# A change to a kernel

A Trainium2 kernel in raw Bass. Each change is traced through the code before it is run; then its result is given, and at the end why.

## The inputs

From the reference program:

~~~python
kernel_name = 'mk_vit_tower_cls_d1_tok_img512_r4_ab0b83'
~~~

The reference program's inputs, by name, type and shape:

~~~text
x: float32 [64, 3, 224, 224]
cls_tok: float32 [1, 1, 128]
L0_tok_conv_w: float32 [768, 128]
L0_tok_conv_b: float32 [128]
L0_tok_cls_token: float32 [1, 1, 128]
L0_tok_pos_embed: float32 [1, 197, 128]
L0_tok_ln1_w: float32 [4, 128]
L0_tok_ln1_b: float32 [4, 128]
L0_tok_qkv_w: float32 [4, 128, 384]
L0_tok_qkv_b: float32 [4, 384]
L0_tok_proj_w: float32 [4, 128, 128]
L0_tok_proj_b: float32 [4, 128]
L0_tok_ln2_w: float32 [4, 128]
L0_tok_ln2_b: float32 [4, 128]
L0_tok_fc1_w: float32 [4, 128, 256]
L0_tok_fc1_b: float32 [4, 256]
L0_tok_fc2_w: float32 [4, 256, 128]
L0_tok_fc2_b: float32 [4, 128]
L0_tok_norm_w: float32 [128]
L0_tok_norm_b: float32 [128]
L0_attn_Wq: float32 [128, 128]
L0_attn_Wk: float32 [128, 128]
L0_attn_Wv: float32 [128, 128]
L0_attn_Wo: float32 [128, 128]
L0_attn_pW1: float32 [64, 1]
L0_attn_pb1: float32 [64]
L0_attn_pW2: float32 [1, 64]
L0_attn_pb2: float32 [1]
L0_ffn_Wq: float32 [128, 1024]
L0_ffn_bq: float32 [1024]
L0_ffn_keys: float32 [8, 2, 64, 64]
L0_ffn_w_down: float32 [4096, 128]
L0_ffn_w_up: float32 [4096, 128]
~~~

## The kernel

This version passes the check below. Parts that the changes do not touch are left out, as marked.

~~~python
from contextlib import ExitStack
import concourse.bass as bass
from concourse import mybir
ALU = mybir.AluOpType
ACT = mybir.ActivationFunctionType
AX = mybir.AxisListType
F32 = mybir.dt.float32
DIM = 128
HEADS = 8
HD = DIM // HEADS
HID = 256
PATCHES = 196
TOK = PATCHES + 1
C = 99
W = 2 * C
# ... lines 16 to 24 left out
NW = 1544
class Count:
    made = []
    def __init__(self, sem, per):
        self.sem, self.per = sem, per
        Count.made.append(self)
    def after(self, it, k):
        return it * self.per + (k + 1)
# ... lines 33 to 39 left out
def build_tower(nc, ctx, B, DEPTH, x_in, base_in, convw_in, layer_in, h, ident):
    NG = B // G
    sb = lambda name, shape: ctx.enter_context(nc.sbuf_tensor(name, shape, F32))
    sem = lambda name: ctx.enter_context(nc.semaphore(name))
# ... lines 44 to 86 left out
    with ExitStack() as c2:
        sb = lambda name, shape, dt=F32: c2.enter_context(nc.sbuf_tensor(name, shape, dt))
        wts = sb("wts", [128, 2, NW])
        identb = sb("identb", [128, 128], BF16)
# ... lines 91 to 97 left out
        rest = sb("rest", [128, 2, 2, W])
# ... lines 99 to 111 left out
        bank = lambda name, p=128: c2.enter_context(nc.psum_tensor(name, [p, 512], F32))
        S = c2.enter_context(nc.psum_tensor("S", [C, 2, 512], F32))
        ST = c2.enter_context(nc.psum_tensor("ST", [C, 2, 512], F32))
        AV = bank("AV")
        WK = [bank(f"WK{i}") for i in range(3)]
# ... lines 117 to 186 left out
        filled = sem("filled")
# ... lines 188 to 201 left out
        def upto(eng, semaphore, count):
            if count > 0:
                eng.wait_ge(semaphore, count)
# ... lines 205 to 222 left out
        flat = lambda t: t.rearrange("p a b -> p (a b)")
# ... lines 224 to 262 left out
        def _(pe):
# ... lines 264 to 302 left out
            def attend(n, j, half):
# ... lines 304 to 307 left out
                for kc in range(2):
                    keys = C if kc == 0 else TOK - C
                    for g in range(4):
                        hd = 4 * half + g
# ... lines 312 to 390 left out
        def _(act):
            A = nc.scalar
            def exps(n, j, p):
                upto(act, st_ready, 4 * number(n, j) + p + 1)
                if p == 0:
                    upto(act, av_half, number(n, j))
                if p == 2:
                    upto(act, av_ready, number(n, j))
                A.activation(probs[:, p].rearrange("p h k w -> p h (k w)"), ST[:, :, 0:2 * W], ACT.Exp,
                             scale=float(HD) ** -0.5).then_inc(st_taken, 1)
# ... lines 401 to 452 left out
        def _(dve):
# ... lines 454 to 472 left out
            def split(n, k):
# ... lines 474 to 478 left out
                part = lambda i: flat(parts[:, t, i, 2 * a:2 * a + 2, :])
# ... lines 480 to 495 left out
            def maximum(n, j, p):
                upto(dve, s_ready, 4 * number(n, j) + p + 1)
                V.tensor_reduce(negmax[:, j, :, 2 * p:2 * p + 2].rearrange("p q h -> p h q"),
                                S[:, :, 0:2 * W].rearrange("p h (q k) -> p h q k", q=2)[:, :, :, 0:TOK],
                                axis=AX.X, op=ALU.max, negate=True).then_inc(s_taken, 1)
# ... lines 501 to 515 left out
            V.memset(vaug[:, :, :, :, :, 0:HD + 1], 1.0).then_inc(filled, 1)
            V.memset(vaug[:, :, :, :, :, HD + 1:32], 0.0).then_inc(filled, 1)
            V.tensor_copy(identb[:], ident[:]).then_inc(filled, 1)
            dve.wait_ge(filled, 6)
# ... lines 520 to 550 left out
        def _(pool):
            P = nc.gpsimd
            def deviations(n, norm):
                upto(pool, mv_done[norm], n + 1)
                P.tensor_scalar(rstd[:, norm], mv[:, norm, :, :, 1], EPS, None, ALU.add).then_inc(veps_done[norm], 1)
                upto(pool, veps_done[norm], n + 1)
                P.tensor_tensor(rstd[:, norm], rstd[:, norm], neghalf[:], ALU.pow).then_inc(rstd_done[norm], 1)
            def add_bias(n, norm):
# ... lines 559 to 563 left out
                P.tensor_tensor(hp, hp, w(n, col, col + 128, C).rearrange("p (n d) -> p n d", n=1)
                                .to_broadcast([C, 2 * G, DIM]), ALU.add).then_inc(bias_added[norm], 1)
            def split_max(n, j):
# ... lines 567 to 569 left out
                P.tensor_copy(mparts[:, j, :, 0], m).then_inc(msplit, 1)
                pool.wait_ge(msplit, done + 1)
                P.tensor_tensor(mrest[:, 0], m, mparts[:, j, :, 0], ALU.subtract).then_inc(msplit, 1)
                pool.wait_ge(msplit, done + 2)
                P.tensor_copy(mparts[:, j, :, 1], mrest[:, 0]).then_inc(msplit, 1)
                pool.wait_ge(msplit, done + 3)
                P.tensor_tensor(mrest[:, 1], mrest[:, 0], mparts[:, j, :, 1], ALU.subtract).then_inc(msplit, 1)
                pool.wait_ge(msplit, done + 4)
                P.tensor_copy(mparts[:, j, :, 2], mrest[:, 1]).then_inc(msplit, 1)
            P.memset(neghalf[:], -0.5).then_inc(filled, 1)
            P.memset(rstd[:], 0.0).then_inc(filled, 1)
            pool.wait_ge(filled, 6)
# ... lines 582 to 591 left out
def build_norm(nc, B, normw_in, cls_in, h):
    with ExitStack() as ctx:
        sb = lambda name, shape: ctx.enter_context(nc.sbuf_tensor(name, shape, F32))
        sem = lambda name: ctx.enter_context(nc.semaphore(name))
# ... lines 596 to 601 left out
        loaded, spare, filled, cls_stored = sem("norm_loaded"), sem("n_spare"), sem("n_filled"), sem("cls_stored")
# ... lines 603 to 618 left out
        def _(dve):
            def statistics(it, img):
# ... lines 621 to 624 left out
                dve.sem_inc(spare, 1)
# ... lines 626 to 631 left out
            with dve.Fori(0, B // G) as it:
# ... lines 633 to 641 left out
                nc.vector.tensor_tensor(z[:, 1].rearrange("p j c d -> p (j c) d"), z[:, 0].rearrange("p j c d -> p (j c) d"),
                                        row(0), ALU.mult).then_inc(scaled.sem, 1)
                dve.wait_ge(scaled.sem, scaled.after(it, 1))
                nc.vector.tensor_tensor(h[:, bass.ds(it * G, G), :, :].rearrange("p j c d -> p (j c) d"),
                                        z[:, 1].rearrange("p j c d -> p (j c) d"), row(1), ALU.add).then_inc(shifted.sem, 1)
                dve.wait_ge(shifted.sem, shifted.after(it, 1))
                dve.sem_inc(spare, 1)
        @block.gpsimd
        def _(pool):
            nc.gpsimd.memset(neghalf[:], -0.5).then_inc(filled, 1)
            pool.wait_ge(filled, 1)
            with pool.Fori(0, B // G + 1) as it:
                pool.wait_ge(mv_done.sem, mv_done.after(it, 1))
                pool.sem_inc(spare, 1)
                nc.gpsimd.tensor_scalar(rstd[:], mv[:, :, :, 1], EPS, None, ALU.add).then_inc(veps_done.sem, 1)
# ... lines 657 to 662 left out
SEG = 2 * HEADS
ROWS = HEADS * W
AT = -(-ROWS // 128)
AU = -(-AT // 2)
def build_attention(nc, B, attw_in, h, ident, tokens):
# ... lines 668 to 671 left out
    with ExitStack() as ctx:
        sb = lambda name, shape: ctx.enter_context(nc.sbuf_tensor(name, shape, F32))
        sem = lambda name: ctx.enter_context(nc.semaphore(name))
# ... lines 675 to 687 left out
        left = sb("a_left", [128, 2, AT, W])
        total = sb("a_total", [128, 2, AT])
        top = sb("a_top", [128, AT, 24])
# ... lines 691 to 703 left out
        loaded, spare, filled = sem("a_loaded"), sem("a_spare"), sem("a_filled")
# ... lines 705 to 738 left out
        def upto(eng, count, n, k):
            eng.wait_ge(count.sem, count.after(n, k))
        @block.sync
        def _(sp):
            sp.dma_start(wts[:], attw_in).then_inc(loaded, 16)
            first = 2 + C
            for n in range(B):
# ... lines 746 to 749 left out
                for slot, row in ((C - 2, 1), (C - 1, 0)):
                    sp.dma_start(to[row:row + 1, :], h[slot:slot + 1, n, 1, :]).then_inc(tokens_stored, 16)
# ... lines 752 to 823 left out
        def _(act):
            def normalise(n, img):
                upto(act, shift_done, n, 1)
                act.sem_inc(spare, 1)
# ... lines 828 to 831 left out
            def front(n, par):
                upto(act, z_turned, n, 1)
                upto(act, v_ready, n, 0)
                nc.scalar.copy(zT[:], z_ps).then_inc(zT_done.sem, 1)
# ... lines 836 to 840 left out
                nc.scalar.copy(kT[:], k_ps).then_inc(k_taken.sem, 1)
# ... lines 842 to 849 left out
            def values(n, par):
                upto(act, v_ready, n, 1)
                nc.scalar.copy(v[:, par, :, 0:DIM], v_ps.rearrange("p (n d) -> p n d", d=DIM)).then_inc(v_taken.sem, 1)
            def back(n):
# ... lines 854 to 861 left out
                act.sem_inc(spare, 1)
                nc.scalar.copy(oT[:].rearrange("p k w -> p (k w)"), OT[:, 0:2 * W]).then_inc(oT_taken.sem, 1)
            act.wait_ge(loaded, 16)
            act.wait_ge(filled, 6)
# ... lines 866 to 870 left out
            with steps(act) as it:
                for k in range(UNROLL):
# ... lines 873 to 876 left out
                    act.sem_inc(spare, 1)
# ... lines 878 to 881 left out
        def _(dve):
# ... lines 883 to 887 left out
            def statistics(n):
                upto(dve, stats_done, n, 2)
                upto(dve, shift_done, n, 0)
                dve.sem_inc(spare, 1)
# ... lines 892 to 894 left out
            def find(n, src, r):
                for half in range(2):
                    if r:
                        upto(dve, cleared, n, 2 * r - 1 + half)
                    dve.sem_inc(spare, 1)
# ... lines 900 to 907 left out
            def both_halves(n, par, src, r):
                for half in range(2):
                    upto(dve, found, n, 2 * r + 1 + half)
                    dve.sem_inc(spare, 1)
                    take_out(n, par, src, r, halves[half], half)
            def pick(n, par, next_img, first=False):
# ... lines 914 to 924 left out
                dve.sem_inc(spare, 1)
                V.memset(top[:, :, TOPK:24], 0.0).then_inc(blanked.sem, 1)
                V.tensor_reduce(small[:, 0:1, :].rearrange("p o s -> p (o s)"), top[:, :, 0:TOPK], axis=AX.X, op=ALU.add
                                ).then_inc(coef_done.sem, 1)
                V.tensor_scalar(small[:, 1, :], total[:, par, :], 1e-8, 1e-8, ALU.add, ALU.mult).then_inc(coef_done.sem, 1)
                statistics(n + 2)
                upto(dve, blanked, n, 1)
                dve.sem_inc(spare, 1)
                take_out(n, par, left[:, par], 2, halves[0][:3])
                upto(dve, coef_done, n, 2)
                V.tensor_tensor(small[:, 2, :], small[:, 0, :], small[:, 1, :], ALU.add).then_inc(coef_done.sem, 1)
                take_out(n, par, left[:, par], 2, halves[0][3:], 0)
                upto(dve, coef_done, n, 3)
                V.reciprocal(small[:, 3, :], small[:, 2, :]).then_inc(coef_done.sem, 1)
                take_out(n, par, left[:, par], 2, halves[1], 1)
            V.memset(v[:], 0.0).then_inc(filled, 1)
            V.memset(mag[:, :, AT - 1, :], 0.0).then_inc(filled, 1)
            V.memset(left[:, :, AT - 1, :], 0.0).then_inc(filled, 1)
            V.memset(total[:, :, AT - 1:AT], 0.0).then_inc(filled, 1)
            V.memset(top[:, AT - 1, :], 0.0).then_inc(filled, 1)
            dve.wait_ge(filled, 6)
# ... lines 946 to 949 left out
            with steps(dve) as it:
                for k in range(UNROLL):
# ... lines 952 to 955 left out
                    V.tensor_tensor(hp, hp, PR[:, 0:2 * DIM], ALU.add).then_inc(added.sem, 1)
                    upto(dve, added, n, 1)
                    dve.sem_inc(spare, 1)
        @block.gpsimd
        def _(pool):
            def deviations(n):
                upto(pool, mv_done, n, 1)
                upto(pool, z_done, n, 0)
                pool.sem_inc(spare, 1)
                nc.gpsimd.tensor_scalar(nmean[:], mv[:, :, 0], -1.0, None, ALU.mult).then_inc(nmean_done.sem, 1)
                nc.gpsimd.tensor_scalar(rstd[:], mv[:, :, 1], EPS, None, ALU.add).then_inc(veps_done.sem, 1)
# ... lines 967 to 970 left out
                nc.gpsimd.tensor_tensor(shift[:], nmean[:], rstd[:], ALU.mult).then_inc(shift_done.sem, 1)
            def weigh(n, par):
                upto(pool, coef_done, n, 4)
                upto(pool, cleared, n, 6)
                pool.sem_inc(spare, 1)
                nc.gpsimd.tensor_tensor(wgt[:], mag[:, par], left[:, par], ALU.subtract).then_inc(kept.sem, 1)
                upto(pool, kept, n, 1)
                nc.gpsimd.tensor_tensor(wgt[:], wgt[:], small[:, 3:4, :].rearrange("p o s -> p s o").to_broadcast([128, AT, W]),
                                        ALU.mult).then_inc(scaled.sem, 1)
            nc.gpsimd.memset(neghalf[:], -0.5).then_inc(filled, 1)
            pool.wait_ge(filled, 6)
# ... lines 982 to 984 left out
            weigh(0, 0)
            with steps(pool) as it:
                for k in range(UNROLL):
# ... lines 988 to 990 left out
                    weigh(n + 1, 1 - par)
FK = 64
TK = 8
NP = 32
TP = 128
STEP = 2 * TP
TG = 32
TL = 2
TURN = 4
# ... lines 1000 to 1006 stand in the diff
    R = SEG * TK
    T = B * W
# ... lines 1009 to 1012 left out
    with ExitStack() as ctx:
        sb = lambda name, shape, dt=F32: ctx.enter_context(nc.sbuf_tensor(name, shape, dt))
        sem = lambda name: ctx.enter_context(nc.semaphore(name))
        bank = lambda name: ctx.enter_context(nc.psum_tensor(name, [128, 512], F32))
        wd = sb("f_wd", [DIM, NP, 128])
        wu = sb("f_wu", [128, NP, DIM])
        wc = sb("f_wc", [128, 2 * HEADS * FK])
        bias = sb("f_bias", [3, 2 * HEADS * FK], BF16)
        ones = sb("f_ones", [3, TP], BF16)
        iota = sb("f_iota", [128, 128, TL], BF16)
# ... lines 1023 to 1028 left out
        shift = sb("f_shift", [TP, 2])
        neghalf = sb("f_neghalf", [TP, 2])
        z = sb("f_z", [TP, 2, DIM])
# ... lines 1032 to 1057 stand in the diff
        AA = [[bank(f"f_AA{s}{c}") for c in range(2)] for s in range(2)]
        OT = bank("f_OT")
        loaded, big_loaded, spare, filled = sem("f_loaded"), sem("f_big_loaded"), sem("f_spare"), sem("f_filled")
        comp_ready, comp_taken = sem("f_comp_ready"), sem("f_comp_taken")
# ... lines 1062 to 1068 stand in the diff
        veps_done = Count(sem("f_veps_done"), 1)
        rstd_done = Count(sem("f_rstd_done"), 1)
        shift_done = Count(sem("f_shift_done"), 1)
        z_done = Count(sem("f_z_done"), 1)
        z_turned = Count(sem("f_z_turned"), 1)
        z_taken = Count(sem("f_z_taken"), 1)
        s_ready = Count(sem("f_s_ready"), 4)
        s_taken = Count(sem("f_s_taken"), 4)
        cols_done = Count(sem("f_cols_done"), 1)
        idx_ready = Count(sem("f_idx_ready"), 1)
        idx_taken = Count(sem("f_idx_taken"), 1)
        diff_done = Count(sem("f_diff_done"), 1)
        exp_done = Count(sem("f_exp_done"), 1)
        inner_ready = Count(sem("f_inner_ready"), NP // 2)
        inner_taken = Count(sem("f_inner_taken"), NP // 2)
        hot_done = Count(sem("f_hot_done"), GROUPS)
        hotc_done = Count(sem("f_hotc_done"), GROUPS)
        hotp_done = Count(sem("f_hotp_done"), GROUPS)
        aa_ready = [Count(sem(f"f_aa_ready{i}"), UNITS // 2) for i in range(2)]
        aa_taken = [Count(sem(f"f_aa_taken{i}"), UNITS // 2) for i in range(2)]
# ... lines 1089 to 1091 left out
        def upto(eng, count, it, k):
            eng.wait_ge(count.sem, count.after(it, k))
# ... lines 1094 to 1103 left out
        with ExitStack() as c2:
# ... lines 1105 to 1127 left out
            def _(pe):
# ... lines 1129 to 1134 left out
                for n in range(2):
                    for s in range(8):
                        mm = nc.tensor.matmul(AA[0][n][:, s * FK:s * FK + FK], bt[:, 8 * n + s, :], kt[:, 8 * n + s, :],
# ... lines 1138 to 1140 left out
            def _(dve):
# ... lines 1142 to 1145 left out
                    nc.vector.tensor_copy(dst[:, (n % 2) * 512:(n % 2) * 512 + 512], src[:]).then_inc(comp_taken, 1)
                dve.wait_ge(big_loaded, 48)
                nc.vector.tensor_copy(iota[:], numbers[:].rearrange("p (i o) -> p i o", o=1).to_broadcast([128, 128, TL])
# ... lines 1149 to 1156 stand in the diff
                nc.vector.tensor_tensor(brest[:, 0], bc[:], bparts[:, 0], ALU.subtract).then_inc(split, 1)
                dve.wait_ge(split, 2)
                nc.vector.tensor_copy(bparts[:, 1], brest[:, 0]).then_inc(split, 1)
                dve.wait_ge(split, 3)
                nc.vector.tensor_tensor(brest[:, 1], brest[:, 0], bparts[:, 1], ALU.subtract).then_inc(split, 1)
# ... lines 1162 to 1164 left out
        hot = sb("f_hot", [128, 2, TG // TL, 128, TL], BF16)
        act_in = sb("f_act", [128, 2, NP, STEP])
        hotp = sb("f_hotp", [128, 2, TG // TL, 3, NP, TL], BF16)
# ... lines 1168 to 1194 left out
                sp.wait_ge(stored[p], 16 * (NS // 2))
        @block.tensor
# ... lines 1197 to 1203 stand in the diff
                for c in range(2):
                    mm = nc.tensor.transpose(WK[:, c * TP:c * TP + TP], z[:, c, :], ident[:])
                mm.then_inc(z_turned.sem, 1)
            def scores(fr, par, k):
# ... lines 1208 to 1211 left out
                nc.tensor.matmul(WK[:], zT[:, par, c * TP:c * TP + TP], wc[:, 512 * f:512 * f + 512], start=True, stop=False)
                nc.tensor.matmul(WK[:], ones[:], bias[:, 512 * f:512 * f + 512], start=False, stop=True).then_inc(s_ready.sem, 1)
# ... lines 1214 to 1221 stand in the diff
                    if k >= 2:
                        upto(pe, inner_taken, fr, k - 1)
# ... lines 1224 to 1230 left out
            def weights(n, u):
                g, slot = u // 2, u % 2
                upto(pe, hot_done, n, g + 1)
                upto(pe, aa_taken[slot], n, u // 2)
                for t in range(UNIT):
                    tt = slot * UNIT + t
                    for pt in range(3):
                        for c in range(2):
                            mm = nc.tensor.matmul(AA[slot][c][:, t * NP:t * NP + NP], hot[64 * c:64 * c + 64, g % 2, tt // TL, :, tt % TL],
                                                  hotp[64 * c:64 * c + 64, g % 2, tt // TL, pt, :, tt % TL],
                                                  start=(pt == 0), stop=(pt == 2))
                mm.then_inc(aa_ready[slot].sem, 1)
            def project(n, par, c):
                if c == 0:
                    for i in range(2):
                        upto(pe, aa_taken[i], n, aa_taken[i].per)
# ... lines 1247 to 1253 left out
            for fr in range(2):
                turn_z(fr)
# ... lines 1256 to 1263 stand in the diff
                    weights(n, u)
                    if has2:
                        if u == 2:
# ... lines 1267 to 1274 stand in the diff
            project(NS - 1, (NS - 1) % 2, 1)
        @block.scalar
        def _(act):
            def normalise(fr, par):
                upto(act, shift_done, fr, 1)
                act.sem_inc(spare, 1)
# ... lines 1281 to 1284 left out
            def copy_z(fr, par):
                upto(act, z_turned, fr, 1)
                nc.scalar.copy(zT[:, par, :], WK[:, 0:STEP]).then_inc(z_taken.sem, 1)
            def copy_scores(fr, par, k):
                c, f = k // 2, k % 2
                upto(act, s_ready, fr, k + 1)
                nc.scalar.copy(sc[:, par, c, 4 * f:4 * f + 4].rearrange("p h s k -> p (h s k)"), WK[:]).then_inc(s_taken.sem, 1)
            def relu(fr, par, some):
                for k in some:
# ... lines 1294 to 1299 stand in the diff
            for fr in range(2):
                act.wait_ge(hx_loaded[fr], 16)
                normalise(fr, fr)
# ... lines 1303 to 1317 stand in the diff
                for u in range(2, UNITS):
# ... lines 1319 to 1327 stand in the diff
            segs = [(c, hd, side) for c in range(2) for hd in range(HEADS) for side in range(2)]
            n_step = [0]
            def mark(ins):
                n_step[0] = n_step[0] % dve_step.per + 1
                ins.then_inc(dve_step.sem, 1)
            def met(fr):
                upto(dve, dve_step, fr, n_step[0])
                dve.sem_inc(spare, 1)
            def then(ins, fr):
                mark(ins)
                met(fr)
            def statistics(fr, par):
# ... lines 1340 to 1344 left out
                dve.sem_inc(spare, 1)
# ... lines 1346 to 1348 left out
            def best_keys(fr, par):
                upto(dve, s_taken, fr, 4)
# ... lines 1351 to 1389 stand in the diff
                                     topf[:].rearrange("p a d c h -> p (a d c) h").rearrange("p e (o h) -> p e o h", o=1
                                                                                            ).to_broadcast([TP, 4 * TK, TK, HEADS]),
                                     ALU.mult))
# ... lines 1393 to 1438 stand in the diff
                                ALU.is_equal).then_inc(hotc_done.sem, 1)
                if g >= 2:
                    upto(dve, aa_ready[1], n, g - 1)
                elif not isinstance(n, int) or n > 0:
                    upto(dve, aa_ready[1], n - 1, g + 3)
                dve.sem_inc(spare, 1)
                upto(dve, hotc_done, n, g + 1)
                e = 3 * t0 // TL
                V.tensor_tensor(hotp[:, g % 2], hotc[:].rearrange("p o a n l -> p a o n l").to_broadcast([128, TG // TL, 3, NP, TL]),
                                part[:, par].rearrange("p a k l -> p (a k) l")[:, e:e + 3 * TG // TL].rearrange(
                                    "p (e o) l -> p e o l", o=1).to_broadcast([128, 3 * TG // TL, NP, TL]).rearrange(
                                        "p (a k) n l -> p a k n l", k=3),
                                ALU.mult).then_inc(hotp_done.sem, 1)
# ... lines 1452 to 1528 stand in the diff
        def _(pool):
            def deviations(n):
                upto(pool, mv_done, n, 1)
                upto(pool, z_done, n, 0)
                pool.sem_inc(spare, 1)
                nc.gpsimd.tensor_scalar(nmean[:], mv[:, :, 0], -1.0, None, ALU.mult).then_inc(nmean_done.sem, 1)
                nc.gpsimd.tensor_scalar(rstd[:], mv[:, :, 1], EPS, None, ALU.add).then_inc(veps_done.sem, 1)
                upto(pool, veps_done, n, 1)
                nc.gpsimd.tensor_tensor(rstd[:], rstd[:], neghalf[:], ALU.pow).then_inc(rstd_done.sem, 1)
# ... lines 1538 to 1550 stand in the diff
        ident = ctx.enter_context(nc.sbuf_tensor("ident", [128, 128], F32))
        ident_loaded = ctx.enter_context(nc.semaphore("ident_loaded"))
        with ExitStack() as c1:
            h = c1.enter_context(nc.sbuf_tensor("h", [C, B, 2, DIM], F32))
            with nc.Block() as block:
                @block.sync
                def _(sp):
                    sp.dma_start(ident[:], ident_in).then_inc(ident_loaded, 16)
                    sp.wait_ge(ident_loaded, 16)
            with ExitStack() as c2:
                build_tower(nc, c2, B, DEPTH, x_in, base_in, convw_in, layer_in, h, ident)
            build_norm(nc, B, normw_in, cls_in, h)
            build_attention(nc, B, attw_in, h, ident, tokens)
        build_ffn(nc, B, ffnq_in, ffnk_in, ffnb_in, iota_in, wdown_in, wup_in, tokens, out.rearrange("b p d -> (b p) d"), ident)
def lay_out(inputs, B):
# ... lines 1566 to 1579 left out
    L = g("qkv_w").shape[0]
    wt = np.zeros((L, 128, NW), f)
# ... lines 1582 to 1600 left out
    for hd in range(HEADS):
# ... lines 1602 to 1626 left out
~~~

## The check

Each version is built for the chip and then run in the instruction-level simulator with its race detector on. The run must end, and the outputs must be finite and agree with the reference within bounds. A version can fail by a data race, a semaphore race, a deadlock, NaN or inf, wrong values, a read of memory that it has not written, or a refusal by the build. The simulator fills memory that was never written with NaN and refuses most reads of bytes that still belong to an earlier tile. The race detector takes semaphore waits and drains, with what follows from them, as order. Queue order serves between TensorE's matmuls and transposes, except in the row-tile case below; on another engine it does not order a compute instruction's write after an earlier compute instruction's read, whatever the distance. It also counts as data races, when nothing orders them, two engines on one PSUM bank and 32-partition quadrant, reads included; two matmuls from different row tiles of one tiling mode into one bank and quadrant; and two Pool instructions in which different Q7 cores both read or both write the same 16 partitions, the cores being counted from each operand's start partition. A wait on an engine's compute instruction covers its earlier compute instructions. Most reads of SBUF or PSUM bytes last written under another tensor's name are refused, padding included.

## Change 1, to the kernel above

~~~diff
--- before.py
+++ after.py
@@ -1000,7 +1000,9 @@
 GROUPS = TP // TG
 UNIT = 16
 UNITS = TP // UNIT
-INNER = (0, 2, 5, 8, 10, 13, 16)
+INNER = (0, 2, 4, 6, 8, 10, 16)
+RANK0 = 1032
+EVEN0 = 258
 def build_ffn(nc, B, ffnq_in, ffnk_in, ffnb_in, iota_in, wdown_in, wup_in, tokens, out, ident):
     BF16 = mybir.dt.bfloat16
     U32 = mybir.dt.uint32
@@ -1032,26 +1034,28 @@
         zT = sb("f_zT", [128, 2, STEP])
         sc = sb("f_sc", [TP, 2, 2, HEADS, 2, FK])
         top = sb("f_top", [TP, SEG, 2, TK])
-        topi = sb("f_topi", [TP, SEG, 2, TK], U32)
+        topi = sb("f_topi", [TP, TK, 2, 2, HEADS], U32)
         topf = sb("f_topf", [TP, TK, 2, 2, HEADS], BF16)
         pairs = sb("f_pairs", [TP, SEG, TK, TK])
         best = sb("f_best", [TP, SEG, TK])
-        besti = sb("f_besti", [TP, SEG, TK], U32)
-        rank = sb("f_rank", [TP, 2, SEG, TK], U32)
+        besti = sb("f_besti", [TP, 2, TK, HEADS], U32)
         rankf = sb("f_rankf", [TP, 2, 2, TK, HEADS], BF16)
         places8 = sb("f_places8", [TP, TK, 2 * R], BF16)
         same = sb("f_same", [TP, TK, 2 * R], BF16)
         pick = sb("f_pick", [TP, TK, 2 * R], BF16)
         half = sb("f_half", [TP, TK // 2 + TK // 4, 2 * R], BF16)
         got = sb("f_got", [TP, 2, R])
-        goti = sb("f_goti", [TP, 3, R], U32)
-        gotf = sb("f_gotf", [TP, 2, R])
-        cols = sb("f_cols", [TP, 3, R])
+        even = sb("f_even", [TP, R], BF16)
+        odd = sb("f_odd", [TP, R])
+        cols = sb("f_cols", [TP, 2, R], BF16)
+        wcol = sb("f_wcol", [TP, R])
+        wparts = sb("f_wparts", [TP, 3, R], BF16)
+        wrest = sb("f_wrest", [TP, 2, R])
+        identb = sb("f_identb", [128, 128], BF16)
         ex = sb("f_ex", [TP, 3, SEG, TK])
         esum = sb("f_esum", [TP, 2, SEG])
         idx = sb("f_idx", [128, 2, 2, TP], BF16)
         part = sb("f_part", [128, 2, TP // TL, 3, TL], BF16)
-        rest = sb("f_rest", [128, 2, TP])
         hotc = sb("f_hotc", [128, 1, TG // TL, NP, TL], BF16)
         WK = bank("f_WK")
         IN = [bank(f"f_IN{i}") for i in range(2)]
@@ -1062,7 +1066,14 @@
         hx_loaded = [sem(f"f_hx_loaded{p}") for p in range(2)]
         hr_loaded = [sem(f"f_hr_loaded{p}") for p in range(2)]
         stored = [sem(f"f_stored{p}") for p in range(2)]
-        dve_step = Count(sem("f_dve_step"), 19)
+        dve_step = Count(sem("f_dve_step"), 12)
+        best_found = Count(sem("f_best_found"), 1)
+        paired = Count(sem("f_paired"), 1)
+        pairs_found = Count(sem("f_pairs_found"), 1)
+        numbered = Count(sem("f_numbered"), 1)
+        topf_done = Count(sem("f_topf_done"), 1)
+        weights_done = Count(sem("f_weights_done"), 1)
+        split_step = Count(sem("f_split_step"), 5)
         stats_done = Count(sem("f_stats_done"), 2)
         mv_done = Count(sem("f_mv_done"), 1)
         nmean_done = Count(sem("f_nmean_done"), 1)
@@ -1149,8 +1160,10 @@
                                       ).then_inc(filled, 1)
                 nc.vector.memset(ones[:], 1.0).then_inc(filled, 1)
                 for a in range(TK):
-                    last = nc.vector.memset(places8[:, a, :], float(a))
+                    nc.vector.memset(places8[:, a, 0:R], float(RANK0 + TK * a))
+                    last = nc.vector.memset(places8[:, a, R:2 * R], float(a))
                 last.then_inc(filled, 1)
+                nc.vector.tensor_copy(identb[:], ident[:]).then_inc(filled, 1)
                 dve.wait_ge(comp_taken, 4)
                 nc.vector.tensor_copy(bparts[:, 0], bc[:]).then_inc(split, 1)
                 dve.wait_ge(split, 1)
@@ -1197,7 +1210,7 @@
         def _(pe):
             def turn_z(fr):
                 if not isinstance(fr, int) or fr >= 2:
-                    upto(pe, idx_taken, fr - 2, 1)
+                    upto(pe, idx_taken, fr - 2, 2)
                 elif fr == 1:
                     upto(pe, s_taken, 0, 4)
                 upto(pe, z_done, fr, 1)
@@ -1214,8 +1227,12 @@
             def turn_cols(fr, behind):
                 upto(pe, s_taken, behind, 4)
                 upto(pe, cols_done, fr, 1)
+                upto(pe, split_step, fr, 5)
+                wk = WK[:].bitcast(BF16)
+                for k in range(2):
+                    mm = nc.tensor.transpose(wk[:, k * TP:k * TP + TP], cols[:, k, :], identb[:])
                 for k in range(3):
-                    mm = nc.tensor.transpose(WK[:, k * TP:k * TP + TP], cols[:, k, :], ident[:])
+                    mm = nc.tensor.transpose(wk[:, (2 + k) * TP:(3 + k) * TP], wparts[:, k, :], identb[:])
                 mm.then_inc(idx_ready.sem, 1)
             def inner(fr, par, some):
                 for k in some:
@@ -1256,8 +1273,8 @@
                 for k in range(4):
                     scores(fr, fr, k)
             inner(0, 0, range(NP // 2))
-            turn_cols(0, 1)
             for n, pair, par, has1, has2, behind in steps(pe):
+                turn_cols(n, n + 1 if has1 else n)
                 for u in range(UNITS):
                     if behind and u < 2:
                         project(n - 1, 1 - par, u)
@@ -1267,8 +1284,6 @@
                             turn_z(n + 2)
                         elif 3 <= u < 7:
                             scores(n + 2, par, u - 3)
-                    if has1 and u == UNITS - 1:
-                        turn_cols(n + 1, n + 2 if has2 else n + 1)
                     if has1 and u >= 2:
                         inner(n + 1, 1 - par, range(INNER[u - 2], INNER[u - 1]))
             project(NS - 1, (NS - 1) % 2, 0)
@@ -1294,6 +1309,15 @@
                     upto(act, inner_ready, fr, k + 1)
                     nc.scalar.activation(act_in[:, par, 2 * k:2 * k + 2, :].rearrange("p n w -> p (n w)"), IN[k % 2][:],
                                          ACT.Relu).then_inc(inner_taken.sem, 1)
+            def copy_cols(fr, par):
+                upto(act, idx_ready, fr, 1)
+                wk = WK[:].bitcast(BF16)
+                nc.scalar.copy(idx[:, par], wk[:, 0:2 * TP].rearrange("p (n t) -> p n t", n=2)).then_inc(idx_taken.sem, 1)
+                nc.scalar.copy(part[:, par].rearrange("p a k l -> p k a l"),
+                               wk[:, 2 * TP:5 * TP].rearrange("p (k a l) -> p k a l", k=3, l=TL)).then_inc(idx_taken.sem, 1)
+            def key_numbers(fr):
+                upto(act, numbered, fr, 1)
+                nc.scalar.copy(topf[:], topi[:]).then_inc(topf_done.sem, 1)
             def exps(fr):
                 upto(act, diff_done, fr, 1)
                 nc.scalar.activation(ex[:, 1], ex[:, 0], ACT.Exp).then_inc(exp_done.sem, 1)
@@ -1303,15 +1327,15 @@
                 copy_z(fr, fr)
                 for k in range(4):
                     copy_scores(fr, fr, k)
+            key_numbers(0)
+            exps(0)
             relu(0, 0, range(NP // 2))
-            exps(0)
             for n, pair, par, has1, has2, behind in steps(act):
+                copy_cols(n, par)
                 if has2:
                     act.wait_ge(hx_loaded[par], pair * 16 + 32)
                     normalise(n + 2, par)
                     copy_z(n + 2, par)
-                    upto(act, cols_done, n, 1)
-                    act.sem_inc(spare, 1)
                 if has1 and behind:
                     upto(act, out_ready, n - 1, 1)
                     act.sem_inc(spare, 1)
@@ -1319,9 +1343,11 @@
                     if has2 and 3 <= u < 7:
                         copy_scores(n + 2, par, u - 3)
                     if has1:
+                        if u == 2:
+                            key_numbers(n + 1)
+                        if u == UNITS - 1:
+                            exps(n + 1)
                         relu(n + 1, 1 - par, range(INNER[u - 2], INNER[u - 1]))
-                        if u == 5:
-                            exps(n + 1)
         @block.vector
         def _(dve):
             V = nc.vector
@@ -1351,39 +1377,41 @@
                 dve.sem_inc(spare, 1)
                 for c, hd, side in segs:
                     last = V.max(top[:, c * HEADS + hd, side, :], sc[:, par, c, hd, side, :])
-                mark(last)
-            def key_numbers(fr, par, some):
-                for c, hd, side in some:
-                    V.max_index(topi[:, c * HEADS + hd, side, :], top[:, c * HEADS + hd, side, :], sc[:, par, c, hd, side, :])
-            def pair_up(fr):
-                mark(V.tensor_tensor(pairs[:],
-                                     top[:, :, 0, :].rearrange("p s (a o) -> p s a o", o=1).to_broadcast([TP, SEG, TK, TK]),
-                                     top[:, :, 1:2, :].to_broadcast([TP, SEG, TK, TK]), ALU.add))
+                last.then_inc(best_found.sem, 1)
+            def key_numbers(fr, par):
+                upto(dve, best_found, fr, 1)
+                dve.sem_inc(spare, 1)
+                for c, hd, side in segs:
+                    last = V.max_index(topi[:, :, side, c, hd], top[:, c * HEADS + hd, side, :], sc[:, par, c, hd, side, :])
+                last.then_inc(numbered.sem, 1)
             def best_pairs(fr):
-                met(fr)
-                V.tensor_copy(topf[:].rearrange("p a d c h -> p (c h) d a"), topi[:])
+                upto(dve, paired, fr, 1)
+                dve.sem_inc(spare, 1)
                 for s in range(SEG):
                     last = V.max(best[:, s, :], pairs[:, s].rearrange("p a b -> p (a b)"))
+                last.then_inc(pairs_found.sem, 1)
+            def pair_numbers(fr):
+                upto(dve, pairs_found, fr, 1)
+                dve.sem_inc(spare, 1)
+                for s in range(SEG):
+                    last = V.max_index(besti[:, s // HEADS, :, s % HEADS], best[:, s, :], pairs[:, s].rearrange("p a b -> p (a b)"))
                 mark(last)
-            def pair_numbers(fr):
+            def first_ranks(fr):
                 met(fr)
-                V.tensor_tensor(ex[:, 0], best[:], best[:, :, 0:1].to_broadcast([TP, SEG, TK]), ALU.subtract).then_inc(diff_done.sem, 1)
-                for s in range(SEG):
-                    last = V.max_index(besti[:, s, :], best[:, s, :], pairs[:, s].rearrange("p a b -> p (a b)"))
-                mark(last)
-            def ranks(fr):
+                mark(V.tensor_scalar(rankf[:, 0], besti[:], RANK0 - 3.5, None, ALU.add))
+            def second_ranks(fr):
                 met(fr)
-                V.tensor_scalar(rank[:, 0], besti[:], 3, None, ALU.logical_shift_right)
-                then(V.tensor_scalar(rank[:, 1], besti[:], 7, None, ALU.bitwise_and), fr)
-                for d in range(2):
-                    last = V.tensor_copy(rankf[:, d].rearrange("p c k h -> p c h k"), rank[:, d].rearrange("p (c h) k -> p c h k", c=2))
-                mark(last)
-            def numbers_at_ranks(fr):
+                flat = lambda x: x.rearrange("p c k h -> p (c k h)")
+                mark(V.scalar_tensor_tensor(flat(rankf[:, 1]), flat(besti[:]), float(RANK0), flat(rankf[:, 0]),
+                                            ALU.add, ALU.subtract))
+            def compare_ranks(fr):
                 met(fr)
                 mark(V.tensor_tensor(same[:],
                                      rankf[:].rearrange("p d c k h -> p (d c k h)").rearrange("p (o r) -> p o r", o=1
                                                                                              ).to_broadcast([TP, TK, 2 * R]),
                                      places8[:], ALU.is_equal))
+            def numbers_at_ranks(fr):
+                upto(dve, topf_done, fr, 1)
                 met(fr)
                 mark(V.tensor_tensor(pick[:].rearrange("p a (e k h) -> p (a e) k h", k=TK, h=HEADS),
                                      same[:].rearrange("p a (e k h) -> p (a e) k h", k=TK, h=HEADS),
@@ -1393,46 +1421,35 @@
             def add_up(fr):
                 met(fr)
                 mark(V.tensor_tensor(half[:, 0:4], pick[:, 0:4], pick[:, 4:8], ALU.add))
-                met(fr)
+                upto(dve, exp_done, fr, 1)
+                V.tensor_reduce(esum[:, 0, :], ex[:, 1], axis=AX.X, op=ALU.add).then_inc(dve_step.sem, 1)
+                n_step[0] += 1
+                upto(dve, dve_step, fr, n_step[0] - 1)
                 mark(V.tensor_tensor(half[:, 4:6], half[:, 0:2], half[:, 2:4], ALU.add))
-                met(fr)
+                upto(dve, dve_step, fr, n_step[0] - 1)
+                V.reciprocal(esum[:, 1, :], esum[:, 0, :]).then_inc(dve_step.sem, 1)
+                n_step[0] += 1
+                upto(dve, dve_step, fr, n_step[0] - 1)
                 mark(V.tensor_tensor(got[:].rearrange("p d r -> p (d r)"), half[:, 4], half[:, 5], ALU.add))
             def places(fr):
+                upto(dve, dve_step, fr, n_step[0] - 1)
+                V.tensor_tensor(wcol[:].rearrange("p (c k h) -> p c h k", c=2, k=TK),
+                                ex[:, 1].rearrange("p (c h) k -> p c h k", c=2),
+                                esum[:, 1, :].rearrange("p (c h o) -> p c h o", c=2, o=1).to_broadcast([TP, 2, HEADS, TK]),
+                                ALU.mult).then_inc(weights_done.sem, 1)
                 met(fr)
-                mark(V.tensor_copy(goti[:, 0, :], got[:, 1]))
-                upto(dve, exp_done, fr, 1)
-                esums = V.tensor_reduce(esum[:, 0, :], ex[:, 1], axis=AX.X, op=ALU.add)
-                mark(esums)
+                then(V.tensor_scalar(even[:], got[:, 1], EVEN0 - 0.5, None, ALU.add), fr)
+                mark(V.scalar_tensor_tensor(odd[:], got[:, 1], float(EVEN0), even[:], ALU.add, ALU.subtract))
+                V.tensor_scalar(cols[:, 1, :], even[:], -float(EVEN0), 0.5, ALU.add, ALU.mult)
                 met(fr)
-                V.tensor_scalar(goti[:, 1, :], goti[:, 0, :], 1, None, ALU.logical_shift_right)
-                V.tensor_scalar(goti[:, 2, :], goti[:, 0, :], 1, None, ALU.bitwise_and)
-                then(V.reciprocal(esum[:, 1, :], esum[:, 0, :]), fr)
-                V.tensor_copy(cols[:, 1, :], goti[:, 1, :])
-                V.tensor_copy(gotf[:, 0, :], goti[:, 2, :])
-                then(V.tensor_tensor(cols[:, 2, :].rearrange("p (c k h) -> p c h k", c=2, k=TK),
-                                     ex[:, 1].rearrange("p (c h) k -> p c h k", c=2),
-                                     esum[:, 1, :].rearrange("p (c h o) -> p c h o", c=2, o=1).to_broadcast([TP, 2, HEADS, TK]),
-                                     ALU.mult), fr)
-                V.scalar_tensor_tensor(cols[:, 0, :], gotf[:, 0, :], float(FK), got[:, 0],
+                V.scalar_tensor_tensor(cols[:, 0, :], odd[:], float(FK), got[:, 0],
                                        ALU.mult, ALU.add).then_inc(cols_done.sem, 1)
-            def split_cols(fr, par):
-                upto(dve, idx_ready, fr, 1)
-                wt = WK[:, 2 * TP:3 * TP].rearrange("p (a l) -> p a l", l=TL)
-                piece = lambda k: part[:, par, :, k, :]
-                left = lambda k: rest[:, k].rearrange("p (a l) -> p a l", l=TL)
-                mark(V.tensor_copy(piece(0), wt))
-                V.tensor_copy(idx[:, par], WK[:, 0:2 * TP].rearrange("p (n t) -> p n t", n=2))
-                met(fr)
-                V.tensor_tensor(left(0), wt, piece(0), ALU.subtract).then_inc(idx_taken.sem, 1)
-                upto(dve, idx_taken, fr, 1)
-                dve.sem_inc(spare, 1)
-                then(V.tensor_copy(piece(1), left(0)), fr)
-                then(V.tensor_tensor(left(1), left(0), piece(1), ALU.subtract), fr)
-                then(V.tensor_copy(piece(2), left(1)), fr)
             def spread(x, k):
                 return x.rearrange("p (a o l) -> p a o l", o=1, l=TL).to_broadcast([128, TG // TL, k, TL])
             def hot_group(n, par, g):
                 t0 = g * TG
+                if g == 0:
+                    upto(dve, idx_taken, n, 2)
                 upto(dve, hotp_done, n, g)
                 V.tensor_tensor(hotc[:, 0], spread(idx[:, par, 1, t0:t0 + TG], NP),
                                 iota[:, 0:NP, :].rearrange("p (o n) l -> p o n l", o=1).to_broadcast([128, TG // TL, NP, TL]),
@@ -1452,77 +1469,76 @@
                 V.tensor_tensor(hot[:, g % 2], spread(idx[:, par, 0, t0:t0 + TG], 128),
                                 iota[:].rearrange("p (o n) l -> p o n l", o=1).to_broadcast([128, TG // TL, 128, TL]),
                                 ALU.is_equal).then_inc(hot_done.sem, 1)
-            def weigh(n, par, u):
+            def weigh(n, par, u, some=(0, 1)):
                 slot, t0 = u % 2, u * UNIT
                 if u == 0:
                     upto(dve, inner_taken, n, NP // 2)
                 upto(dve, aa_ready[slot], n, u // 2 + 1)
-                for c in range(2):
+                for c in some:
                     sl = act_in[:, par, :, c * TP + t0:c * TP + t0 + UNIT]
                     last = V.tensor_tensor(sl, sl, AA[slot][c][:].rearrange("p (t n) -> p n t", n=NP), ALU.mult)
-                last.then_inc(aa_taken[slot].sem, 1)
+                if c == 1:
+                    last.then_inc(aa_taken[slot].sem, 1)
             def add_back(n, par):
                 upto(dve, out_ready, n, 1)
                 hp = hr[:, par].rearrange("p c d -> p (c d)")
                 V.tensor_tensor(hp, hp, OT[:, 0:2 * DIM], ALU.add).then_inc(added.sem, 1)
-            dve.wait_ge(filled, 4)
+            dve.wait_ge(filled, 5)
             dve.wait_ge(big_loaded, 48)
             for fr in range(2):
                 dve.wait_ge(hx_loaded[fr], 16)
                 statistics(fr, fr)
             best_keys(0, 0)
-            met(0)
-            key_numbers(0, 0, segs)
-            pair_up(0)
-            for stage in (best_pairs, pair_numbers, ranks):
-                stage(0)
+            key_numbers(0, 0)
+            best_pairs(0)
+            pair_numbers(0)
+            first_ranks(0)
+            second_ranks(0)
+            compare_ranks(0)
             numbers_at_ranks(0)
             add_up(0)
             places(0)
-            split_cols(0, 0)
-            hot_group(0, 0, 0)
             assert n_step[0] == dve_step.per, n_step
             for n, pair, par, has1, has2, behind in steps(dve):
                 fr, other = n + 1, 1 - par
                 if has2:
                     dve.wait_ge(hx_loaded[par], pair * 16 + 32)
                     statistics(n + 2, par)
-                hot_group(n, par, 1)
                 if has1:
                     best_keys(fr, other)
-                weigh(n, par, 0)
+                hot_group(n, par, 0)
                 if has1:
-                    met(fr)
-                    key_numbers(fr, other, segs[:16])
-                weigh(n, par, 1)
-                hot_group(n, par, 2)
+                    key_numbers(fr, other)
+                hot_group(n, par, 1)
                 if behind:
                     dve.wait_ge(hr_loaded[other], pair * 16 + 16 * par)
                     add_back(n - 1, other)
-                if has1:
-                    key_numbers(fr, other, segs[16:])
-                    pair_up(fr)
+                weigh(n, par, 0)
+                weigh(n, par, 1)
+                hot_group(n, par, 2)
                 weigh(n, par, 2)
+                weigh(n, par, 3)
                 if has1:
                     best_pairs(fr)
-                weigh(n, par, 3)
                 hot_group(n, par, 3)
+                weigh(n, par, 4)
+                weigh(n, par, 5)
                 if has1:
                     pair_numbers(fr)
-                weigh(n, par, 4)
+                weigh(n, par, 6, (0,))
                 if has1:
-                    ranks(fr)
-                weigh(n, par, 5)
+                    first_ranks(fr)
+                weigh(n, par, 6, (1,))
+                if has1:
+                    second_ranks(fr)
+                weigh(n, par, 7, (0,))
+                if has1:
+                    compare_ranks(fr)
+                weigh(n, par, 7, (1,))
                 if has1:
                     numbers_at_ranks(fr)
-                weigh(n, par, 6)
-                if has1:
                     add_up(fr)
                     places(fr)
-                weigh(n, par, 7)
-                if has1:
-                    split_cols(fr, other)
-                    hot_group(fr, other, 0)
             dve.wait_ge(hr_loaded[(NS - 1) % 2], 16 * (NS // 2))
             add_back(NS - 1, (NS - 1) % 2)
         @block.gpsimd
@@ -1538,13 +1554,47 @@
                 upto(pool, nmean_done, n, 1)
                 upto(pool, rstd_done, n, 1)
                 nc.gpsimd.tensor_tensor(shift[:], nmean[:], rstd[:], ALU.mult).then_inc(shift_done.sem, 1)
+            def split_weights(fr):
+                P = nc.gpsimd
+                upto(pool, weights_done, fr, 1)
+                pool.sem_inc(spare, 1)
+                P.tensor_copy(wparts[:, 0], wcol[:]).then_inc(split_step.sem, 1)
+                upto(pool, split_step, fr, 1)
+                P.tensor_tensor(wrest[:, 0], wcol[:], wparts[:, 0], ALU.subtract).then_inc(split_step.sem, 1)
+                upto(pool, split_step, fr, 2)
+                pool.sem_inc(spare, 1)
+                P.tensor_copy(wparts[:, 1], wrest[:, 0]).then_inc(split_step.sem, 1)
+                upto(pool, split_step, fr, 3)
+                P.tensor_tensor(wrest[:, 1], wrest[:, 0], wparts[:, 1], ALU.subtract).then_inc(split_step.sem, 1)
+                upto(pool, split_step, fr, 4)
+                pool.sem_inc(spare, 1)
+                P.tensor_copy(wparts[:, 2], wrest[:, 1]).then_inc(split_step.sem, 1)
+            def pair_up(fr, gated):
+                upto(pool, best_found, fr, 1)
+                if gated:
+                    upto(pool, hot_done, fr - 1, 1)
+                nc.gpsimd.tensor_tensor(pairs[:],
+                                        top[:, :, 0, :].rearrange("p s (a o) -> p s a o", o=1).to_broadcast([TP, SEG, TK, TK]),
+                                        top[:, :, 1:2, :].to_broadcast([TP, SEG, TK, TK]), ALU.add).then_inc(paired.sem, 1)
+            def differences(fr, gated):
+                upto(pool, pairs_found, fr, 1)
+                if gated:
+                    upto(pool, hot_done, fr - 1, GROUPS)
+                nc.gpsimd.tensor_tensor(ex[:, 0], best[:], best[:, :, 0:1].to_broadcast([TP, SEG, TK]),
+                                        ALU.subtract).then_inc(diff_done.sem, 1)
             nc.gpsimd.memset(neghalf[:], -0.5).then_inc(filled, 1)
-            pool.wait_ge(filled, 4)
+            pool.wait_ge(filled, 5)
             deviations(0)
             deviations(1)
+            pair_up(0, False)
+            differences(0, False)
             for n, pair, par, has1, has2, behind in steps(pool):
+                split_weights(n)
                 if has2:
                     deviations(n + 2)
+                if has1:
+                    pair_up(n + 1, True)
+                    differences(n + 1, True)
 def build(nc, B, DEPTH, x_in, base_in, convw_in, layer_in, ident_in, normw_in, cls_in, attw_in, ffnq_in, ffnk_in, ffnb_in, iota_in, wdown_in, wup_in, out):
     tokens = nc.dram_tensor("tokens", (B * W, DIM), F32).ap()
     with ExitStack() as ctx:
~~~

### Trace

1. Hunks in order.
 - Constants: INNER becomes (0,2,4,6,8,10,16); RANK0 = 1032 and EVEN0 = 258 are added.
 - Buffers: topi and besti are re-laid; rank, goti, gotf and rest go. even, odd, wcol, wparts, wrest and identb come; cols becomes two bf16 rows.
 - Semaphores: dve_step goes from 19 to 12; seven new Counts appear (best_found, paired, pairs_found, numbered, topf_done, weights_done, split_step).
 - Fill: places8 gets two ranges, identb is copied, and `filled` is awaited at 5.
 - PE: turn_z waits `idx_taken, fr - 2, 2`. turn_cols does five bf16 transposes into WK and moves to the head of each step.
 - ACT: copy_cols, key_numbers and a later exps.
 - DVE: rank arithmetic by rounding, split_cols removed, hot_group(n, par, 0) moved into step n, schedule reordered.
 - Pool: split_weights, pair_up and differences.

2. Count base. `after` returns `it * self.per + (k + 1)`. `upto(pe, aa_taken[slot], n, u // 2)` at n=0, u=0 asks for 1 before any unit has been taken. `upto(act, s_ready, fr, k + 1)` for the first score asks for 2. So each semaphore starts from 1, though the lines that set it are left out. A wait with k therefore means "k increments of trip `it`", given `per` increments per trip.

3. dve_step. The marks are pair_numbers 1, first_ranks 2, second_ranks 3, compare_ranks 4, numbers_at_ranks 5, half[0:4] 6, tensor_reduce 7, half[4:6] 8, reciprocal 9, got 10, even 11, odd 12. This agrees with 12 and with the assert. In add_up, half[4:6] waits for n_step-1 = 6, which is half[0:4]. The reciprocal waits for n_step-1 = 7, the reduce. got waits for 8. wcol waits for 9, the reciprocal. All name the right producer.

4. Is the rounding right? rankf[:, 0] is b + 1028.5 in bf16, whose step between 1024 and 2048 is 8. With b = 8a + r the value lies from 1028.5+8a to 1035.5+8a and rounds to 1032+8a, which is the places8 value `RANK0 + TK * a`. The second rank is (b + 1032) - (1032 + 8a) = r. For even, g + 257.5 in steps of 2 gives 258 for g=0 and 1, and 320 for g=63. odd is then 0 or 1, and cols[:, 1] is (even - 258) * 0.5, from 0 to 31. cols[:, 0] is at most 127. All are exact in bf16.

5. Layout. `topi[:, :, side, c, hd]` has the order a, d, c, h that the topf view uses. besti's c, k, h order matches rankf[:, d]. Both close.

6. Fill and space. `filled` receives iota, ones, places8, identb and Pool's neghalf, five in all. Per partition the removals (rank 1024, goti 1536, gotf 1024, rest 1024, cols 1024) exceed the additions (even 256, odd 512, wcol 512, wparts 768, wrest 1024, identb 256), so space shrinks.

7. WK as bf16. Five runs of 128 two-byte elements make 1280 bytes, inside one 2 KiB bank. The Trainium skill's page on PSUM says that a 2-byte transpose lands correctly where pairs are aligned, with unit step and even runs; these are.

8. idx_taken. copy_cols writes idx with `.then_inc(idx_taken.sem, 1)` and then part with another `.then_inc(idx_taken.sem, 1)`: two increments per step. The removed split_cols made one. The declaration is `idx_taken = Count(sem("f_idx_taken"), 1)`. It stands after nmean_done, between the hunk at 1062 and the one at 1149, so no hunk alters it. Does per = 1 still fit?
 - n=0: the wait `upto(dve, idx_taken, n, 2)` asks for 0+3 = 3. Base 1 plus two copies is 3. Correct.
 - n=1: it asks for 1+3 = 4. After step 0 the value is 3, so the idx copy of step 1 alone brings 4, and the part copy is not covered.
 - n=2: it asks for 5. The value is already 5 after step 1's two copies, so nothing of step 2's copies is covered. A later n passes ever earlier.

9. Does another wait close it on DVE at n=1? Before hot_group(1, 1, 0), DVE runs statistics (partly left out) and best_keys(2). The latter waits `s_taken, fr, 4`, and those score copies precede copy_cols(1) on ACT, having been issued in step 0. Inside hot_group the waits are hotp_done and hotc_done (DVE's own) and `aa_ready[1], n - 1, g + 3`, a unit of step 0. The aa_ready of step 1 cannot come first, because weights(1, 0) waits for hot_done. None of the printed waits follows the second ACT copy of step 1. The multiply into hotp reads `part[:, par]` while ACT may be writing it.

10. At n=2, idx itself is open too. DVE finishes places(2) at the end of step 1 and enters step 2. Meanwhile PE's turn_cols must wait for Pool's split_weights (five dependent operations), and then come five transposes and ACT's copy. DVE's wait is already met, so its compare may read idx[:, 0] still holding step 0's columns. That is an unordered read against write, with wrong numbers possible behind it.

11. PE side. turn_z(n + 2) waits `idx_taken, fr - 2, 2`. At n=1 it asks for 4, so `WK[:, c * TP:c * TP + TP]` may be written while ACT's second copy reads the same WK bank. At u=2 PE has waited for hot_done(1), whose order goes back to the same weak wait. normalise on ACT comes after copy_cols in program order, and turn_z also waits z_done(n + 2). Where that increment is on normalise's activation on ACT, it covers the earlier ACT copies (a wait on an engine's compute instruction covers its earlier compute instructions); the incrementing line is left out. So this place may close; the DVE one does not.

12. Deadlock check. The weak wait only passes early. exps(n + 1) at u=7 needs diff_done, which needs best_pairs and hot_group 3; DVE issues both before add_up waits exp_done. key_numbers at u=2 needs numbered, issued before weigh 0. The relu groups need PE's inner after weights(n, u), whose aa_taken is at most two units back. No cycle shows.

13. Other handovers. pairs is rewritten by Pool after `hot_done, fr - 1, 1`, which follows pair_numbers on DVE. ex[:, 0] is written after the last hot_done of the step before, past DVE's exp_done wait. topi is rewritten after DVE met topf_done. wcol and cols are rewritten after aa_ready of the step, which follows turn_cols on PE and its split_step wait. These close.

14. Weighing. The arithmetic, the step counts and the other new semaphores hold. The one open place is idx_taken: two increments per trip against per = 1. From n=1 DVE's read of part, and from n=2 its read of idx too, have no order against ACT's writes. The prologue `for fr in range(2)` means at least two steps, so n=1 is reached. Stale values could follow, but the detector should meet the unordered access first. The forecast is a data race.

Verdict before the run: it fails with a data race (chance of passing: 4 in 100).

### Result

The version failed with a data race.

~~~text
RaceCondition: Single-core race (core 0)
READ(f_part) without proper synchronization with prior op WRITE(f_part) which is Activation instruction #4721, but this READ is only synchronized with Activation instructions through #4720.
Prior Instruction I-62111 : ACT TensorCopy out=[dt.bfloat16@f_part_set+384:[[768, 128], [2, 3], [6, 64], [1, 2]]] in=[dt.bfloat16@f_WK_set+256:[[1024, 128], [1, 384]]]  update:S[f_idx_taken]++1
Current Instruction I-63173 : DVE TensorTensor wait:S[f_hotc_done]>=6 out=[dt.bfloat16@f_hotp_set:[[6144, 128], [1, 3072]]] in=[dt.bfloat16@f_hotc_set:[[1024, 128], [64, 16], [0, 3], [1, 64]], dt.bfloat16@f_part_set+384:[[768, 128], [2, 48], [0, 32], [1, 2]]] op=AluOpType.mult  update:S[f_hotp_done]++1
~~~

## Trying a fix

Steps 8 and 9 found it. `wait:S[f_hotc_done]>=6` is n=1, g=0 (4+2). #4721 is the f_part copy, while DVE is covered only through #4720, since idx_taken asks 4, not 5. The declaration must count two increments per trip; this mends PE's turn_z wait too.

~~~diff
--- before.py
+++ after.py
@@ -1088,5 +1088,5 @@
         cols_done = Count(sem("f_cols_done"), 1)
         idx_ready = Count(sem("f_idx_ready"), 1)
-        idx_taken = Count(sem("f_idx_taken"), 1)
+        idx_taken = Count(sem("f_idx_taken"), 2)
         diff_done = Count(sem("f_diff_done"), 1)
         exp_done = Count(sem("f_exp_done"), 1)
~~~

With per = 2 the waits in hot_group and turn_z ask for 2n+3, exactly the base 1 plus both copies of every trip through n. ACT issues copy_cols(n) before anything that needs turn_z(n + 2), so no cycle appears. No space changes. The remaining risk is a later fault hidden by this race, such as a left-out wait on filled, whose total rose to 5; the printed handovers close, so passing is likely. Chance of passing: 85 in 100.

The patched version passed the check.

The pass confirms that counting two increments per trip orders the reads of part and idx in the checked run; it proves nothing of a chip, where the patched version was not run. This is a cure: the waits now ask for both copies of their own trip and for nothing beyond them. The change stays whole. The forecast's worry about `filled` concerned left-out lines, and the run raised nothing there.

## Why change 1 failed

The rule is in the code: `after` returns `it * self.per + (k + 1)`, so a wait fits its trip only if `per` equals the increments made in each trip. Before the change DVE wrote idx and part itself in `split_cols`, and `idx_taken` rose once per trip, which `per` of 1 matched. With the copies moved to ACT, DVE's order rests on this count alone.

A chip could be harmed: the Trainium skill's architecture overview calls unsynced access by independent engines a real hazard. By the arithmetic, the n=2 wait of 5 is already met after step 1, so stale columns could be used (not run).

The trace in hindsight. Step 8 decided it, by evaluating the wait at n=1 and n=2 and not only at n=0. Step 9 found the exact read and showed that no other printed wait stood behind it. The start value of 1 in step 2 was inferred past left-out lines. The message agrees with it: the wait for 4 covered ACT only through #4720, the instruction before the part copy, whereas from a start of 0 it would have covered #4721 too. Step 10, stale idx at n=2, was not reached by the failing run. Step 11's doubt over WK rested on the left-out `z_done` line and stays open for the failing version; in the patched version the `turn_z` wait counts both copies.

To carry over. When a change alters how often a counted semaphore rises in each trip, here by moving the copies into two instructions that each increment it, check that the per-trip constant follows. Evaluate the wait at the second trip, since the first comes out right with either constant.
